# A change to a kernel

A Trainium2 kernel in raw Bass. Each change is traced through the code before it is run; then its result is given, and at the end why.

## The inputs

From the reference program:

~~~python
kernel_name = 'mk_perceiver_d2_seqx_r4_950e23'
~~~

The reference program's inputs, by name, type and shape:

~~~text
x: float32 [8, 64, 512]
ctx_512: float32 [8, 1601, 128]
L0_xattn_Wq: float32 [512, 512]
L0_xattn_Wkv_expand: float32 [1024, 128]
L0_xattn_Wout: float32 [512, 512]
L0_attn_w_qkv: float32 [512, 1536]
L0_attn_w_proj: float32 [512, 512]
L0_ffn_Wg: float32 [2, 512, 8]
L0_ffn_bg: float32 [2, 8]
L0_ffn_Wup: float32 [6, 512, 256]
L0_ffn_bup: float32 [6, 256]
L0_ffn_Wsw: float32 [6, 256, 256]
L0_ffn_bsw: float32 [6, 256]
L0_ffn_Wdn: float32 [6, 256, 512]
L0_ffn_bdn: float32 [6, 512]
L0_ffn_Wsu: float32 [512, 512]
L0_ffn_bsu: float32 [512]
L0_ffn_Wsa: float32 [256, 256]
L0_ffn_bsa: float32 [256]
L0_ffn_Wsd: float32 [512, 512]
L0_ffn_bsd: float32 [512]
L1_xattn_Wq: float32 [2048, 512]
L1_xattn_w_kc_q: float32 [16, 128, 384]
L1_xattn_w_kc_kv: float32 [16, 128, 128]
L1_xattn_W_qr: float32 [16, 384, 64]
L1_xattn_W_kr: float32 [16, 128, 64]
L1_xattn_Wo: float32 [512, 2048]
L1_attn_W_in: float32 [4384, 512]
L1_attn_conv_w: float32 [2304, 4]
L1_attn_conv_b: float32 [2304]
L1_attn_dt_bias: float32 [32]
L1_attn_A_log: float32 [32]
L1_attn_D_param: float32 [32]
L1_attn_norm_w: float32 [2048]
L1_attn_W_out: float32 [512, 2048]
L1_ffn_gate_w: float32 [512, 8]
L1_ffn_Wg: float32 [8, 512, 256]
L1_ffn_Wu: float32 [8, 512, 256]
L1_ffn_Wd: float32 [8, 256, 512]
L1_ffn_A: float32 [8, 512, 16]
L1_ffn_B: float32 [8, 16, 512]
~~~

## The kernel

This version passes the check below. Parts that the changes do not touch are left out, as marked.

~~~python
from contextlib import ExitStack
import numpy as np
import concourse.bass as bass
from concourse import mybir
F32 = mybir.dt.float32
F32R = mybir.dt.float32r
BF16 = mybir.dt.bfloat16
ALU = mybir.AluOpType
ACT = mybir.ActivationFunctionType
AX_X = mybir.AxisListType.X
P = 128
B, S, H = 8, 64, 512
T = B * S
FT = H // P
# ... lines 15 to 34 left out
    half = CHUNK // 2
# ... lines 36 to 57 left out
CONSTANTS, CONSTANT_COLS = offsets([
    ("ident", P), ("mean", P), ("rope", P), ("causal", S), ("upto", S), ("after", P),
# ... lines 60 to 69 left out
def shape_constants():
# ... lines 71 to 77 left out
    put("mean", np.full((P, P), 1.0 / H, np.float32))
# ... lines 79 to 101 left out
    put("lower", np.broadcast_to((e[None, :] < e[:, None]).astype(np.float32).reshape(1, -1), (P, NE * NE)))
# ... lines 103 to 112 left out
def lay_out(i):
# ... lines 114 to 211 left out
    every = lambda a: np.broadcast_to(a.reshape(1, -1), (P, a.size))
# ... lines 213 to 239 left out
def perceiver_stack(nc, x_in, ctx_first, ctx_in, weights, small_in, constants_in, rope_k_in, x_out):
    starts = plan_starts()
    last_stage = LAST_STAGE
    with ExitStack() as held:
        def sb(name, shape, dt=F32, scope=None):
            return (scope or held).enter_context(nc.sbuf_tensor(name, shape, dt))
        def sem(name):
            return held.enter_context(nc.semaphore(name))
# ... lines 248 to 253 left out
        mean_w = sb("mean_w", [P, P])
# ... lines 255 to 257 left out
        psum = held.enter_context(nc.psum_tensor("psum", [P, 8, 512], F32))
        def bank(k):
            return psum[:, k, :]
# ... lines 261 to 264 left out
        def over_batches(ap):
            return ap.unsqueeze(1).broadcast_to([P, B, S])
# ... lines 267 to 323 left out
        with ExitStack() as scope:
# ... lines 325 to 336 left out
            y_sum = sb("y_sum", [P, 2, T], F32, scope)
            y_sq = sb("y_sq", [P, 2, T], F32, scope)
            sq_sum = sb("sq_sum", [P, T], F32, scope)
            gated_pair = decay_in[:, :, :, :, :, :].rearrange("p b a g h t -> p (b a g h t)").rearrange(
                "p (k a t) -> p k a t", k=4, a=2)
        with ExitStack() as scope:
            ctx_pair = sb("ctx_pair", [P, 2, 2, T], F32R, scope)
            lat_pair = sb("lat_pair", [P, 2, 2, T], F32R, scope)
        ln_scope.close()
        with ExitStack() as scope:
            kv_t = sb("kv_t", [P, 2, 2, CTX + 1], F32R, scope)
            expo = sb("expo", [P, 2, 2, CTX + 1], F32, scope)
            expo_t = sb("expo_t", [P, 4, 2, 512], F32R, scope)
            out_c = sb("out_c", [P, 256], F32, scope)
            sb("clear_of_absorb_pair", [P, 4, 320], F32, scope)
            q_pair = sb("q_pair", [P, 2, 2, 256], F32R, scope)
            part_max = sb("part_max", [P, 2, 4], F32, scope)
            neg_m = sb("neg_m", [P, 2], F32, scope)
            part_sum = sb("part_sum", [P, 2, 2, 3], F32, scope)
            sums = sb("sums", [P, 2, 2], F32, scope)
            kv_pair = sb("kv_pair", [P, 2, 2, KT, CD], F32R, scope)
            rope_k = sb("rope_k", [P, 2, KT, CD], F32, scope)
            kv = sb("kv", [P, KT, CD], F32, scope)
            kv_turn = sb("kv_turn", [P, KT, CD], F32, scope)
            first_keys_raw = kv_turn[:, :, :].rearrange("p k d -> p (k d)")
        inputs_in, mean_set = sem("inputs_in"), sem("mean_set")
        tile_in = [sem("tile_in_0"), sem("tile_in_1"), sem("tile_in_2"), sem("tile_in_3")]
        smalls_in = sem("smalls_in")
        chunk_in = [sem("chunk_in_0"), sem("chunk_in_1")]
        quarter_in = [sem("quarter_in_0"), sem("quarter_in_1"), sem("quarter_in_2"), sem("quarter_in_3")]
        chunk_high = sem("chunk_high")
        chunk_split = sem("chunk_split")
# ... lines 369 to 375 stand in the diff
        ln_squared_late = sem("ln_squared_late")
        stored = sem("stored")
        v_done, keys_done = sem("v_done"), sem("keys_done")
        q_in, k_in, v_in = sem("q_in"), sem("k_in"), sem("v_in")
        qk_turned, rope_steps = sem("qk_turned"), sem("rope_steps")
        scores, maxed, shifted, expd = sem("scores"), sem("maxed"), sem("shifted"), sem("expd")
        prob_turned, prob_in = sem("prob_turned"), sem("prob_in")
        attended, heads_high, heads_low = sem("attended"), sem("heads_high"), sem("heads_low")
        out_done = sem("out_done")
        logits, logits_in = sem("logits"), sem("logits_in")
        gated, gate_exp = sem("gated"), sem("gate_exp")
        gate_step = sem("gate_step")
        rows_turned, rows_in = sem("rows_turned"), sem("rows_in")
        spread, spread_in = sem("spread"), sem("spread_in")
        first, second = sem("first"), sem("second")
        hid_in, hid_high, hid_low = sem("hid_in"), sem("hid_high"), sem("hid_low")
        silu_done, mid_step = sem("silu_done"), sem("mid_step")
        mid_high, mid_low = sem("mid_high"), sem("mid_low")
        lora_done, lora_in = sem("lora_done"), sem("lora_in")
        bias_set = sem("bias_set")
        mixed_out = sem("mixed_out")
        second_in, second_high, second_low = sem("second_in"), sem("second_high"), sem("second_low")
        x_kept = sem("x_kept")
        hk_done, hk_high, hk_low = sem("hk_done"), sem("hk_high"), sem("hk_low")
        absorb_high, absorb_low = sem("absorb_high"), sem("absorb_low")
        q_done = sem("q_done")
        heads_summed, inv_log, inverse, heads_scaled = sem("heads_summed"), sem("inv_log"), sem("inverse"), sem("heads_scaled")
        q_big = sem("q_big")
        q_by_cos, q_by_sin, q_rotated = sem("q_by_cos"), sem("q_by_sin"), sem("q_rotated")
# ... lines 405 to 481 left out
        def _(sp):
# ... lines 483 to 491 left out
            for region in REGIONS:
                if region[1] == starts["D1"] + 2:
                    stage, n0, at0, widths, reps = region
                    run_region(sp, (stage, n0, at0, widths, 1), load)
                    sp.wait_ge(x_ready, 4 * 3)
# ... lines 497 to 522 left out
            sp.wait_ge(x_ready, 4 * (STAGES.index(last_stage) + 1))
# ... lines 524 to 526 left out
        def _(pool):
# ... lines 528 to 538 left out
            def context_steps(b, buffer, reused):
# ... lines 540 to 550 left out
                pool.tensor_tensor(kv[:, :, :], kv[:, :, :], kv_turn[:, :, :], ALU.add).then_inc(kv_step, 1)
# ... lines 552 to 573 left out
            def first_context_steps():
                half = CD // 2
                pool.wait_ge(ctx_loaded, 16)
                for a, tiles in enumerate((slice(0, 7), slice(7, KT))):
# ... lines 578 to 586 left out
                    pool.tensor_tensor(kv[:, tiles, :], kv[:, tiles, :], kv_turn[:, tiles, :], ALU.add
# ... lines 588 to 605 left out
            def decays_low(i):
                upto = constant("upto").unsqueeze(1).unsqueeze(1).broadcast_to([P, 2, 4, S])
# ... lines 608 to 610 left out
                for half in range(2):
                    pool.tensor_tensor(decay_in[:, i % 2, 1, 2 * half:2 * half + 2, :, :], upto,
                                       a_low[:, 2 * half:2 * half + 2, 4 * i:4 * i + 4].unsqueeze(3)
                                       .broadcast_to([P, 2, 4, S]), ALU.mult).then_inc(decay_low, 1)
# ... lines 615 to 650 left out
                else:
                    steps = first_context_steps()
                    for head in range(reps):
                        run_region(pool, ("D1", n0 + 2 * head, at0 + head * sum(widths) * P, widths, 1), split)
                        if head == 2:
                            pool.wait_ge(tables_in, 16)
                        if 2 <= head < 12:
                            next(steps)
                if n0 + 3 != starts["D3"]:
                    continue
                for k in range(2):
                    pool.wait_ge(qu_high, k + 1)
                    pool.tensor_tensor(q_pair[:, k, 1, :], big[:, 256 * k:256 * k + 256],
                                       q_pair[:, k, 0, :].bitcast(F32), ALU.subtract).then_inc(qu_low, 1)
                for part in range(4):
                    first_keys_low(part)
                pool.wait_ge(keys_low, 4)
                whole(context_steps(1, 1, False))
                with pool.Fori(1, B // 2) as i:
                    for j in range(2):
                        whole(context_steps(2 * i + j, j, True))
        CB, DB, EB, FB = starts["C"], starts["D1"], starts["E"], starts["F"]
        D3B = starts["D3"]
        BB = starts["B"]
        A_OUT, B_OUT, E_OUT = 1 + FT, BB + 2 + FT, EB + 1 + IT
        SPREAD_0 = (0, GATED, 2 * GATED)
        GATE_STEPS = (16, 16, 19)
        GATE_0 = (0, 16, 32)
        GATE_SHIFTED = (4, 4, 2)
# ... lines 680 to 685 stand in the diff
            return BB + 2 + f if f else BB
        A_OUT_BANKS, B_OUT_BANKS = (3, 4, 5, 6), (0, 1, 3, 4)
        def attention_banks(u):
            return ((1, 2), (1, 2), (7, 0)) if u < FT else ((3, 4), (5, 6), (7, 2))
        ROW_CHUNKS = ((0, 400), (400, 400), (800, 400), (1200, 401))
        C_CHUNKS = 5 * NE
        def up_chunk(p, e, m):
            base = CB + C_CHUNKS * p
            if e < 3:
                return base + (((0, 1), (2, 4), (5, 7)), ((0, 1), (2, 3), (5, 6)))[p][e][m]
            return base + 5 * e - 4 + m
        def c_chunks(p, e):
            base = CB + C_CHUNKS * p
            sw = base + ((3, 6), (4, 7))[p][e] if e < 2 else base + 5 * e
            down = base + 5 * e + 8 if e < NE - 2 else base + 5 * NE - 4 + 2 * (e - NE + 2)
            return sw, down
        def turned_batch(i, k, last):
            return 2 * i + 1 if k < 3 else 2 * i + 2 if k in (4, 5, 6) and not last else None
        TURN_BANKS = (4, 5, 7)
        KEYS_BANK = 0
        FIRST_ROWS = {(0, 0): (1, 2, 0, 4), (0, 1): (5, 6, 7, 3)}
        def row_banks(unit, r):
            return FIRST_ROWS[unit, r] if isinstance(unit, int) and (unit, r) in FIRST_ROWS else (0, 1, 2, 3)
        def pair_bank(h):
            return 1 if h % 2 == 0 else 5
        def context_groups(k, last):
            order = [("exps", q) for q in range(3, 7)]
            if turned_batch(0, k, last) is not None:
                order = ([*order[:1], ("keys", 0), *order[1:]],
                         [*order[:1], ("keys", 1), order[1], ("keys", 2), *order[2:]],
                         [("keys", 3), *order])[k % 4]
            before = [("exps", q) for q in range(3)] + order
            return [(*g, TURN_BANKS[n % 3], before[n]) for n, g in enumerate(order)]
        def f_chunks(e):
            return (FB + 3 * e, FB + 3 * e + 1) if isinstance(e, int) and e < 2 else (FB + 3 * e + 1, FB + 3 * e + 2)
        HALVES = (slice(0, T // 2), slice(T // 2, T))
        def conv_bank(v, m):
            return m if v else 4 + m
        def runs(stage):
            return STAGES.index(stage) <= STAGES.index(last_stage)
        @block.tensor
        def _(pe):
            def product(out, w, act, start=False, stop=False):
                pe.matmul(out, w(0), act(0), start=start, stop=False)
                pe.matmul(out, w(0), act(1), start=False, stop=False)
                return pe.matmul(out, w(1), act(0), start=False, stop=stop)
            def tokens(pair, k):
                return lambda part: pair[:, part, k, :]
            def tile_of(slot, t):
                return lambda part: weight(slot, part, t)
            def chunk_ready(n):
                pe.wait_ge(chunk_split, n + 1)
            def open_sums():
                for m in range(FT):
                    pe.matmul(bank(4 + m), zero_b[:, 0:P], zero_b[:, :], start=True, stop=False)
# ... lines 741 to 752 stand in the diff
                else:
                    pe.wait_ge(ln_squared, 2 * k + 2 * min(k, 1) + 2 * half + pair + 1)
                for f in (2 * pair, 2 * pair + 1):
                    mm = pe.matmul(bank(LN_BANKS[k][1 + half])[:, 0:T // 2], mean_w[:, :], sq[:, f, HALVES[half]],
                                   start=f == 0, stop=f == FT - 1)
                if pair:
                    mm.then_inc(ln_var, 1)
            def layer_norm(k, first, meanwhile=None):
                if not k:
                    pe.wait_ge(mean_set, 1)
                means(k, range(first, FT))
                for half in range(2):
                    if k and not half:
                        keep_going(LN_BANKS[k][1], 6)
                    for pair in range(2):
                        square_sums(k, half, pair)
                if meanwhile is not None:
                    meanwhile()
            def half_tokens(half, f):
                return lambda part: xn[:, part, f, HALVES[half]]
            def normal_tiles(k, tiles):
                for group, (half, first_f, end_f) in enumerate(NORMAL_GROUPS):
                    pe.wait_ge(ln_high, 5 * k + group + 1)
                    for out, weights_of, _ in tiles:
                        for f in range(first_f, end_f):
                            w, act = weights_of(f), half_tokens(half, f)
                            pe.matmul(out[:, HALVES[half]], w(0), act(0), start=f == 0, stop=False)
                            pe.matmul(out[:, HALVES[half]], w(1), act(0), start=False, stop=False)
                    pe.wait_ge(ln_low, 5 * k + group + 1)
                    for out, weights_of, signal in tiles:
                        for f in range(first_f, end_f):
                            mm = pe.matmul(out[:, HALVES[half]], weights_of(f)(0), half_tokens(half, f)(1),
# ... lines 785 to 857 left out
            def out_products(n0, banks, units, tiles, heads):
                for k in heads:
                    pe.wait_ge(heads_low, 2 * (units - FT + k + 1))
                    for m in tiles:
                        product(bank(banks[m]), tile_of((n0 + m // 2) % 2, FT * (m % 2) + k), tokens(heads_out, k),
                                start=k == 0)
            def last_out_products(n0, banks, units, norm):
                for m in range(FT):
# ... lines 866 to 869 left out
                    product(bank(banks[m]), tile_of((n0 + m // 2) % 2, FT * (m % 2) + FT - 1), tokens(heads_out, FT - 1),
# ... lines 871 to 1079 left out
            if runs("D"):
# ... lines 1081 to 1157 left out
                def score_row(i, k, r, chunks=range(4)):
# ... lines 1159 to 1163 left out
                    banks = row_banks(unit, r)
                    for c in chunks:
                        if isinstance(unit, int) and (unit, r) == (1, 0):
                            pe.wait_ge(exp_done, 6 if c < 3 else 9)
                        elif banks == (0, 1, 2, 3):
# ... lines 1169 to 1173 left out
                        product(bank(banks[c])[:, 0:402],
# ... lines 1175 to 1187 left out
                def add_values(i, k, q):
                    unit, buffer = 8 * i + k, (k // 4) % 2
                    if q == 0:
# ... lines 1191 to 1194 left out
                        for r in range(2):
                            pe.transpose(bank(6)[:, 256 + P * r:256 + P * r + P],
                                         sums[:, 1, r:r + 1].broadcast_to([P, P]), constant("ident"))
                    pe.wait_ge(exp_t_low, 7 * unit + q + 1)
                    for t in range(2 * q, min(2 * q + 2, KT)):
                        rows = P if t < KT - 1 else LASTK
                        cols = slice((t % 2) * 256, (t % 2) * 256 + 256)
                        mm = product(bank(6)[:, 0:256],
                                     lambda part, t=t, rows=rows: kv_pair[0:rows, buffer, part, t, :],
                                     lambda part, rows=rows, cols=cols: expo_t[0:rows, q % 4, part, cols],
# ... lines 1205 to 1286 left out
            if runs("E"):
# ... lines 1288 to 1297 left out
                def state_scores():
                    pe.wait_ge(conv_silu, 2)
                    for g in range(G):
                        for half in range(2):
                            cols = slice((2 * g + half) * S, (2 * g + half + 1) * S)
                            mm = pe.matmul(bank(7)[half * S:(half + 1) * S, g * S:(g + 1) * S], bc_t[:, 0, cols],
                                           bc_t[:, 1, cols], start=True, stop=True)
# ... lines 1305 to 1330 left out
                def turn_inner(i):
# ... lines 1332 to 1334 left out
                    for m in range(2):
                        for g in range(G):
                            cols = slice(g * P, (g + 1) * P)
                            mm = pe.transpose(bank(4 + m)[:, cols], xs_t[:, i % 2, m, cols], constant("ident"))
# ... lines 1339 to 1352 left out
                def square_means():
                    pe.wait_ge(sq_added, IT)
                    pe.matmul(bank(4), constant("mean"), sq_sum[:, :], start=True, stop=True).then_inc(norm_sum, 1)
# ... lines 1356 to 1443 left out
        def _(act):
            def layer_norm(k):
                def squares(half, pair):
                    act.wait_ge(ln_centred, 4 * k + 2 * half + pair + 1)
                    act.activation(sq[:, 2 * pair:2 * pair + 2, HALVES[half]], xc[:, 2 * pair:2 * pair + 2, HALVES[half]],
                                   ACT.Square).then_inc(ln_squared, 1)
                def deviation(half):
                    cols = HALVES[half]
                    act.wait_ge(ln_var, 2 * k + half + 1)
                    act.activation(rstd[:, cols], bank(LN_BANKS[k][1 + half])[:, 0:T // 2], ACT.Ln, bias=eps[:, 0:1]
                                   ).then_inc(ln_log, 1)
                    act.wait_ge(ln_log, 2 * k + half + 1)
                    act.activation(rstd[:, cols], rstd[:, cols], ACT.Exp, scale=-0.5).then_inc(ln_rstd, 1)
                def high(group):
                    half, first, end = NORMAL_GROUPS[group]
                    act.wait_ge(ln_normal, 5 * k + group + 1)
                    act.copy(xn[:, 0, first:end, HALVES[half]], xc[:, first:end, HALVES[half]]).then_inc(ln_high, 1)
# ... lines 1461 to 1527 left out
            def spread_copies(p, experts, banks):
                for e in experts:
                    act.wait_ge(spread, SPREAD_0[p] + e + 1)
                    act.copy(wide_w[:, e, :], bank(banks[e])).then_inc(spread_in, 1)
# ... lines 1532 to 1586 left out
            if runs("D"):
# ... lines 1588 to 1639 left out
                def exps(i, k, r, step):
                    buffer = k % 2
                    banks = row_banks(8 * i + k, r)
                    if step == 0:
                        act.wait_ge(max_done, 2 * (8 * i + k) + r + 1)
                        act.activation(expo[:, buffer, r, 0:800].rearrange("p (c n) -> p c n", c=2),
                                       psum[:, banks[0]:banks[0] + 2, 0:400], ACT.Exp, bias=neg_m[:, r:r + 1],
                                       accum_out=part_sum[:, buffer, r, 0:1]).then_inc(exp_done, 1)
                    else:
                        at, width = ROW_CHUNKS[step + 1]
                        act.activation(expo[:, buffer, r, at:at + width], bank(banks[step + 1])[:, 0:width], ACT.Exp,
# ... lines 1651 to 1810 left out
                    gated_high(c)
                    if c < 7:
                        gated_squares(c - 1)
                    if c >= 6:
                        gated_squares(c)
                act.wait_ge(norm_sum, 1)
                act.activation(rstd[:, :], bank(4), ACT.Ln, bias=eps[:, 0:1], scale=H / INNER).then_inc(norm_log, 1)
                act.wait_ge(norm_log, 1)
                act.activation(rstd[:, :], rstd[:, :], ACT.Exp, scale=-0.5).then_inc(norm_inv, 1)
            if runs("F"):
                layer_norm(5)
                logits_copy(2)
                gate_exps(2)
                def silus_f(e):
                    for m in range(2):
                        act.wait_ge(first, e + 1) if m == 0 else act.wait_ge(chunk_used, f_chunks(e)[0] + 1)
                        act.activation(act_o[:, m, :], bank(m), ACT.Silu).then_inc(silu_done, 1)
                silus_f(0)
                act.wait_ge(chunk_used, FB + 3)
                act.copy(lora_h[:, :], bank(7)).then_inc(lora_in, 1)
                spread_copies(2, range(6), F_SPREAD_BANKS)
                act.wait_ge(mid_step, 4 * 2 * NE + 2)
                silus_f(1)
                spread_copies(2, range(6, NE), F_SPREAD_BANKS)
                with act.Fori(2, NE) as e:
                    act.wait_ge(mid_step, 4 * (2 * NE + e))
                    silus_f(e)
        @block.vector
        def _(dve):
            def low(out, value, high):
# ... lines 1841 to 1847 stand in the diff
                def late_squares():
                    dve.wait_ge(ln_centred, 4 * k + 4)
                    for pair in range(2):
                        tiles = xc[:, 2 * pair:2 * pair + 2, HALVES[1]]
                        dve.tensor_tensor(sq[:, 2 * pair:2 * pair + 2, HALVES[1]], tiles, tiles, ALU.mult
                                          ).then_inc(ln_squared_late, 1)
                def normalise(group):
                    half, first, end = NORMAL_GROUPS[group]
                    cols = HALVES[half]
                    dve.wait_ge(ln_rstd, 2 * k + half + 1)
                    tiles = xc[:, first:end, cols]
                    dve.tensor_tensor(tiles, tiles, rstd[:, cols].unsqueeze(1).broadcast_to([P, end - first, T // 2]),
                                      ALU.mult).then_inc(ln_normal, 1)
                def normal_low(group):
                    half, first, end = NORMAL_GROUPS[group]
# ... lines 1863 to 1869 stand in the diff
                    late_squares()
                if meanwhile is not None:
                    meanwhile()
                normalise(0)
                normalise(1)
                for group in range(5):
# ... lines 1876 to 1889 stand in the diff
            dve.memset(mean_w[:, :], 1.0 / H).then_inc(mean_set, 1)
            def first_inputs():
                dve.wait_ge(inputs_in, 16)
                dve.tensor_copy(first_pair[:, 0, :], first_raw[:, :]).then_inc(setup, 1)
                dve.wait_ge(setup, 3)
                low(first_pair[:, 1, :], first_raw[:, :], first_pair[:, 0, :]).then_inc(setup, 1)
                dve.wait_ge(smalls_in, 32)
                dve.tensor_copy(ident_b[:, :], constant("ident")).then_inc(setup, 1)
                dve.tensor_copy(mask_b[:, :, :], constant("causal").unsqueeze(1).broadcast_to([P, 4, S])).then_inc(setup, 1)
                for n, name in enumerate(("c_gate", "f_gate")):
                    w = small_at(name).rearrange("p (n k e) -> p n k e", k=FT, e=NE)
                    high, rest = (gate_w[:, part, 2 * n:2 * n + (2, 1)[n], :, :] for part in range(2))
                    dve.tensor_copy(high, w).then_inc(setup, 1)
                    dve.wait_ge(setup, 7 + 2 * n)
                    low(rest, w, high).then_inc(setup, 1)
            def rope_parts(f):
                for side, (out, raw) in enumerate(((q_t[:, :], q_raw), (k_t[:, 0, :], k_raw))):
                    dve.wait_ge(chunk_used, b_chunk(f) + 1) if side else dve.wait_ge(q_done, f + 1)
                    if f:
                        dve.wait_ge(scores, FT + f)
                    for to, table in ((out, "cos_b"), (raw[:, :], "sin_b")):
                        dve.tensor_tensor(by_batch(to), by_batch(bank(side)), over_batches(constant(table)),
                                          ALU.mult).then_inc(rope_steps, 1)
            def rope_sums(f):
                for side, out in enumerate((q_t[:, :], k_t[:, 0, :])):
                    dve.wait_ge(qk_turned, 2 * f + side + 1)
                    dve.tensor_tensor(out, out, bank(side), ALU.add).then_inc(rope_steps, 1)
            def attention_shifts(u):
                dve.wait_ge(scores, u + 1)
                score_blocks = [psum[:, 3 + 2 * pair:5 + 2 * pair, 0:4 * S].rearrange("p h (c k) -> p h c k", k=S)
# ... lines 1920 to 1923 left out
                for pair in range(2):
                    heads = slice(2 * pair, 2 * pair + 2)
                    dve.wait_ge(maxed, 2 * u + pair + 1)
                    dve.tensor_tensor(prob[:, u % 2, heads, :, :], score_blocks[pair],
                                      neg_max[:, heads, :].unsqueeze(3).broadcast_to([P, 2, 4, S]), ALU.add
# ... lines 1929 to 1974 left out
            def bcast(ap):
                return ap.broadcast_to([P, G, NE])
            def take_top(value, count, weights_in):
                theirs = gate_p[:, value, :, :].unsqueeze(2).broadcast_to([P, G, NE, NE])
                own = gate_s[:, value, :, :].unsqueeze(3).broadcast_to([P, G, NE, NE])
# ... lines 1980 to 1982 left out
                step(dve.tensor_tensor(ties_s[:, :, :, :], pairs_p[:, 1, :, :, :],
                                       lower.unsqueeze(1).broadcast_to([P, G, NE, NE]), ALU.mult))
                step(dve.tensor_tensor(pairs_p[:, 0, :, :, :], pairs_p[:, 0, :, :, :], ties_s[:, :, :, :], ALU.add))
                step(dve.tensor_reduce(gate_p[:, 3, :, :], pairs_p[:, 0, :, :, :], AX_X, ALU.add))
# ... lines 1987 to 1996 left out
            def gate_c(p):
# ... lines 1998 to 2001 left out
                over_tokens = bias.unsqueeze(1).broadcast_to([P, G, NE])
                step(dve.tensor_tensor(gate_p[:, 0, :, :], logit_p, over_tokens, ALU.add))
                step(dve.tensor_reduce(gate_col[:, 0, :, :], gate_p[:, 0, :, :], AX_X, ALU.max))
                step(dve.tensor_tensor(gate_s[:, 0, :, :], logit_p, over_tokens, ALU.add))
# ... lines 2006 to 2008 left out
                step(dve.tensor_reduce(gate_col[:, 1, :, :], gate_p[:, 4, :, :], AX_X, ALU.add))
                step(dve.reciprocal(gate_col[:, 2, :, :], gate_col[:, 1, :, :]))
                step(dve.tensor_tensor(gate_p[:, 5, :, 0:GATED], gate_p[:, 4, :, 0:GATED],
                                       gate_col[:, 2, :, :].broadcast_to([P, G, GATED]), ALU.mult))
                split_weights()
            def gate_f():
# ... lines 2015 to 2018 left out
                step(dve.tensor_reduce(gate_col[:, 1, :, :], gate_p[:, 2, :, :], AX_X, ALU.add))
# ... lines 2020 to 2024 left out
                step(dve.tensor_reduce(sum_p, gate_p[:, 4, :, :], AX_X, ALU.add))
# ... lines 2026 to 2083 left out
            if runs("C"):
                layer_norm(2)
                bias_in = small_at("c_down_bias", W_ROWS)
                select_in()
                dve.tensor_copy(bias_r[:, :], bias_in).then_inc(bias_set, 1)
                dve.wait_ge(bias_set, 1)
                low(bias_r[64:W_ROWS, :], bias_in[64:W_ROWS, :], bias_r[64:W_ROWS, :])
                dve.memset(wide_w[:, GATED:NE, :], 1.0)
                for p in range(2):
                    hidden_low(p, 0)
                    gate_c(p)
                    products_c(p, 0)
                    rows_copy(p)
                    hidden_low(p, 1)
                    weighted_c(p, 0)
                    middle_low(p, 0)
                    for e in range(1, NE):
                        products_c(p, e)
                        weighted_c(p, e)
                        if e < NE - 1:
                            hidden_low(p, e + 1)
                        middle_low(p, e)
                        if p and e == 2:
                            for m in range(FT):
                                dve.tensor_tensor(x[:, m, :], x[:, m, :], xc[:, m, :], ALU.add).then_inc(x_kept, 1)
                    last_chunk = CB + C_CHUNKS * (p + 1) - 1
                    for m in range(FT):
                        sum_ready(p, m, last_chunk)
                        if p == 0:
                            dve.tensor_tensor(sq[:, m, :], xc[:, m, :], bank(4 + m), ALU.add).then_inc(second_in, 1)
                            if m:
                                dve.wait_ge(second_high, m)
# ... lines 2116 to 2122 stand in the diff
            if runs("D"):
                layer_norm(3)
                cos_q = constant("cos_q").rearrange("p (k s) -> p k s", k=QT)
                sin_q = constant("sin_q").rearrange("p (k s) -> p k s", k=QT)
                def states_low(h):
                    dve.wait_ge(hk_high, h + 1)
                    low(hk_pair[:, h % 2, 1, :], bank(6 if h == 1 else 0), hk_pair[:, h % 2, 0, :]).then_inc(hk_low, 1)
                def absorb_lows(h):
                    dve.wait_ge(absorb_high, h + 1)
                    low(absorb_pair[:, h % 2, 1, :], bank(4)[:, 0:QT * P], absorb_pair[:, h % 2, 0, :]
                        ).then_inc(absorb_low, 1)
                def two_tiles(ap):
                    return ap.rearrange("p k (b s) -> p k b s", s=S)
                def two_tables(ap):
                    return ap[:, 0:2, :].unsqueeze(2).broadcast_to([P, 2, B, S])
                def pair_by_sin(h):
                    dve.wait_ge(q_big, h + 1)
                    if h:
                        dve.wait_ge(q_rotated, QT * h - 1)
                    dve.tensor_tensor(two_tiles(by_sin[:, 0:2, :]), two_tiles(psum[:, pair_bank(h):pair_bank(h) + 2, :]), two_tables(sin_q),
                                      ALU.mult).then_inc(q_by_sin, 1)
                def pair_by_cos(h):
                    dve.wait_ge(q_by_sin, 2 * h + 1)
                    dve.tensor_tensor(two_tiles(psum[:, pair_bank(h):pair_bank(h) + 2, :]), two_tiles(psum[:, pair_bank(h):pair_bank(h) + 2, :]), two_tables(cos_q),
                                      ALU.mult).then_inc(q_by_cos, 1)
                def last_by_sin(h):
                    dve.wait_ge(chunk_used, DB + 2 * h + 3)
                    if h:
                        dve.wait_ge(q_rotated, QT * h)
                    dve.tensor_tensor(by_batch(by_sin[:, 2, :]), by_batch(bank(4)),
# ... lines 2153 to 2156 left out
                def rotated(h, k):
# ... lines 2158 to 2160 left out
                    dve.tensor_tensor(tile, tile, by_sin[:, (1, 0, 2)[k], :], ALU.add).then_inc(q_rotated, 1)
# ... lines 2162 to 2198 left out
                def half_max(i, k, r, half):
                    row = 2 * (8 * i + k) + r
                    banks = row_banks(8 * i + k, r)
                    first = banks[2 * half]
                    dve.wait_ge(scored, 4 * row + 2 * half + 2)
                    if banks[2 * half + 1] == first + 1:
                        dve.tensor_reduce(part_max[:, r, half:half + 1], psum[:, first:first + 2, 0:402],
                                          mybir.AxisListType.XY, ALU.max).then_inc(max_part, 1)
                    else:
                        dve.tensor_reduce(part_max[:, r, 2:3], bank(banks[3])[:, 0:402], AX_X, ALU.max)
# ... lines 2209 to 2215 left out
                def row_scales(i, k):
                    unit = 8 * i + k
                    dve.wait_ge(exp_done, 6 * unit + 9)
                    dve.tensor_reduce(sums[:, 0, :], part_sum[:, k % 2, :, :], AX_X, ALU.add).then_inc(summed, 1)
# ... lines 2220 to 2257 left out
                        dve.tensor_tensor(big[:, bass.ds(256 * unit, 256)], out_c[:, :], bank(6)[:, 256:512],
                                          ALU.mult).then_inc(context_done, 1)
                dve.sem_inc(context_done, 1)
                for unit, r in ((0, 0), (0, 1), (1, 0)):
                    half_max(0, unit, r, 0)
                    row_max(0, unit, r)
                    if r == 1:
                        row_scales(0, 0)
                for q in range(2):
                    exp_t_in(0, 0, q, TURN_BANKS[q])
                for i in range(B // 2 - 1):
                    units(i, False)
                units(B // 2 - 1, True)
                def head_context(h, buffer):
                    dve.wait_ge(ctx_high, h + 1)
                    dve.tensor_tensor(by_batch(ctx_pair[:, buffer, 1, :]),
                                      big[:, :].rearrange("p (b c) -> p b c", b=B)[:, :, bass.ds(h * S, S)],
                                      by_batch(ctx_pair[:, buffer, 0, :]).bitcast(F32), ALU.subtract
                                      ).then_inc(ctx_low, 1)
                def latents_in(h, buffer):
                    dve.wait_ge(lat_high, h + 1)
                    low(lat_pair[:, buffer, 1, :], bank(buffer), lat_pair[:, buffer, 0, :]).then_inc(lat_low, 1)
                head_context(0, 0)
                head_context(1, 1)
                with dve.Fori(0, XH // 2 - 1) as i:
                    for j in range(2):
                        latents_in(2 * i + j, j)
                        head_context(2 * i + j + 2, j)
                for j in range(2):
# ... lines 2287 to 2293 stand in the diff
                def convolve(v, tile, m):
                    acc = by_batch(conv_acc[:, m, :])
                    for t in range(CONV_K - 1):
                        if t == 0:
                            dve.wait_ge(conv_last, 2 * v + m + 1)
                        else:
                            dve.wait_ge(conv_step, 6 * v + 3 * m + t)
                        w = CONV_K * (tile + m) + t
                        late = CONV_K - 1 - t
                        dve.scalar_tensor_tensor(out=acc[:, :, late:], in0=by_batch(bank(conv_bank(v, m)))[:, :, 0:S - late],
                                                 scalar=conv_w[:, w:w + 1], in1=acc[:, :, late:], op0=ALU.mult, op1=ALU.add
                                                 ).then_inc(conv_step, 1)
                def heads(ap):
                    return ap.rearrange("p (g h) -> p g h", h=MH)
                dt, a = heads(dt_s[:, 0, :]), heads(dt_s[:, 1, :])
                dve.tensor_copy(after_r[:, :], constant("after"))
                convolve(0, IT, 0)
                dve.wait_ge(dt_done, 1)
                dve.tensor_tensor(dt, heads(bank(2)[:, 0:G * MH]), small_at("dt_bias").unsqueeze(1).broadcast_to([P, G, MH]),
                                  ALU.add).then_inc(dt_step, 1)
                dve.wait_ge(dt_step, 1)
                dve.tensor_scalar(dt_s[:, 1, :], dt_s[:, 0, :], 0.0, None, ALU.max).then_inc(dt_step, 1)
                dve.scalar_tensor_tensor(out=dt_s[:, 2, :], in0=dt_s[:, 0, :], scalar=-1.0, in1=dt_s[:, 0, :],
                                         op0=ALU.mult, op1=ALU.min).then_inc(dt_step, 1)
                convolve(0, IT, 1)
                dve.wait_ge(dt_exp, 2)
                dve.wait_ge(dt_step, 3)
                dve.tensor_tensor(dt_s[:, 0, :], dt_s[:, 1, :], dt_s[:, 4, :], ALU.add).then_inc(dt_step, 1)
                dve.wait_ge(dt_step, 4)
                dve.wait_ge(a_exp, 1)
                dve.scalar_tensor_tensor(out=a, in0=dt, scalar=-1.0, in1=exp_a[:, :].unsqueeze(1).broadcast_to([P, G, MH]),
# ... lines 2325 to 2329 left out
                def decays(i):
                    upto = constant("upto").unsqueeze(1).unsqueeze(1).broadcast_to([P, 2, 4, S])
# ... lines 2332 to 2334 left out
                    for half in range(2):
                        dve.tensor_tensor(decay_in[:, i % 2, 0, 2 * half:2 * half + 2, :, :], upto,
                                          a_high[:, 2 * half:2 * half + 2, 4 * i:4 * i + 4].unsqueeze(3)
                                          .broadcast_to([P, 2, 4, S]), ALU.mult).then_inc(decay_ready, 1)
                def mixes(i):
                    if i:
                        dve.wait_ge(y_done, i)
                    for half in range(2):
                        dve.wait_ge(decay_exp, 2 * i + half + 1)
                        dve.tensor_tensor(mix[:, 2 * half:2 * half + 2, :, :],
                                          bank(6 + half).rearrange("p (g h t) -> p g h t", g=2, h=4),
                                          g_mask[:, 2 * half:2 * half + 2, :].unsqueeze(2).broadcast_to([P, 2, 4, S]),
                                          ALU.mult).then_inc(mixed, 1)
                def inner_by_dt(i):
                    dve.wait_ge(xs_turned, i + 1)
                    for m in range(2):
                        dve.tensor_tensor(xdt[:, :, 2 * m:2 * m + 2, :],
                                          bank(4 + m).rearrange("p (g h d) -> p g h d", g=G, h=2),
                                          dt[:, :, 4 * i + 2 * m:4 * i + 2 * m + 2].unsqueeze(3)
                                          .broadcast_to([P, G, 2, MP]), ALU.mult).then_inc(xdt_ready, 1)
                def halves(ap):
                    return ap.rearrange("p (g e t) -> p e g t", e=2, t=S)
                def outputs(i):
                    y = [psum[:, 4:6, G * S * m:G * S * (m + 1)].rearrange("p e (g t) -> p e g t", t=S) for m in range(2)]
                    dve.wait_ge(y_done, i + 1)
                    for m in range(2):
                        for half in range(2):
                            sums = bank(4 + half)[:, G * S * m:G * S * (m + 1)].rearrange("p (g t) -> p g t", t=S)
                            dve.scalar_tensor_tensor(out=sums, in0=by_parity(xs_t[:, i % 2, m, :], half),
                                                     scalar=small_at("skip")[:, 2 * i + m:2 * i + m + 1], in1=sums,
                                                     op0=ALU.mult, op1=ALU.add).then_inc(y_added, 1)
# ... lines 2366 to 2373 left out
                dve.tensor_tensor(g_mask[:, :, :], bank(7)[:, 0:G * S].rearrange("p (g t) -> p g t", g=G),
                                  constant("upto").unsqueeze(1).broadcast_to([P, G, S]), ALU.mult).then_inc(g_masked, 1)
# ... lines 2376 to 2397 left out
                def squares_added(c):
                    for kk in range(2):
                        tile = 2 * c + kk
                        dve.wait_ge(y_squared, tile + 1)
                        if tile == 0:
                            dve.tensor_copy(sq_sum[:, :], y_sq[:, 0, :]).then_inc(sq_added, 1)
                        else:
                            dve.wait_ge(sq_added, tile)
                            square = bank(4 + kk) if c >= 2 else y_sq[:, kk, :]
                            dve.tensor_tensor(sq_sum[:, :], sq_sum[:, :], square, ALU.add).then_inc(sq_added, 1)
                gated_low(0)
                outputs(IT // 2 - 2)
                gated_low(1)
                squares_added(0)
                inner_by_dt(IT // 2 - 1)
                mixes(IT // 2 - 1)
                gated_low(2)
                squares_added(1)
                outputs(IT // 2 - 1)
                for c in range(3, 8):
                    gated_low(c)
                    if c < 7:
                        squares_added(c - 1)
                    if c >= 6:
                        squares_added(c)
                dve.wait_ge(norm_inv, 1)
                for m in range(FT):
                    dve.wait_ge(e_out, m + 1) if m < FT - 1 else dve.wait_ge(chunk_used, E_OUT + 8)
                    if m >= 2:
# ... lines 2427 to 2433 stand in the diff
                dve.tensor_copy(select_lora_r[:, :], constant("select_lora", 32 + NE))
                gate_f()
                rows_copy(2)
                products_f(0)
                dve.wait_ge(lora_in, 1)
                dve.wait_ge(lora_done, 1)
                dve.tensor_tensor(lora_w[:, :], lora_h[:, :], bank(4), ALU.mult).then_inc(lora_in, 1)
                dve.wait_ge(spread_in, SPREAD_0[2] + 1)
                middle(0)
                dve.wait_ge(lora_in, 2)
                dve.tensor_copy(lora_pair[:, 0, :], lora_w[:, :]).then_inc(lora_in, 1)
                dve.wait_ge(lora_in, 3)
                low(lora_pair[:, 1, :], lora_w[:, :], lora_pair[:, 0, :]).then_inc(lora_in, 1)
                def expert_f(e):
                    products_f(e)
                    middle(e, f_chunks(e)[1] + (2 if isinstance(e, int) else 1))
                dve.wait_ge(spread_in, SPREAD_0[2] + 2)
                expert_f(1)
                dve.wait_ge(spread_in, SPREAD_0[2] + NE)
                with dve.Fori(2, NE) as e:
                    dve.wait_ge(second, 2 * NE + e + 1)
# ... lines 2455 to 2461 stand in the diff
    import concourse.bacc as bacc
    from concourse.bass_utils import run_bass_kernel_spmd
    nc = bacc.Bacc("TRN2", target_bir_lowering=False, num_devices=1)
    arrays = lay_out({name: np.asarray(a) for name, a in inputs.items()})
    order = ("x", "ctx_first", "ctx", "weights", "small", "constants", "rope_k")
    args = [nc.dram_tensor(f"in_{name}", arrays[name].shape, F32, kind="ExternalInput").ap() for name in order]
    out = nc.dram_tensor("out", (P, FT, T), F32, kind="ExternalOutput").ap()
    perceiver_stack(nc, *args, out)
    r = run_bass_kernel_spmd(nc, [{f"in_{name}": arrays[name] for name in order}], core_ids=[0])
    return np.ascontiguousarray(r.results[0]["out"].transpose(2, 1, 0).reshape(B, S, H))
~~~

## The check

Each version is built for the chip and then run in the instruction-level simulator with its race detector on. The run must end, and the outputs must be finite and agree with the reference within bounds. A version can fail by a data race, a semaphore race, a deadlock, NaN or inf, wrong values, a read of memory that it has not written, or a refusal by the build. The simulator fills memory that was never written with NaN and refuses most reads of bytes that still belong to an earlier tile.

## Change 1, to the kernel above

~~~diff
--- before.py
+++ after.py
@@ -369,7 +369,7 @@
         pool_started = sem("pool_started")
         chunk_used = sem("chunk_used")
         setup = sem("setup")
-        x_ready = sem("x_ready")
+        x_ready, x_late = sem("x_ready"), sem("x_late")
         ln_mean, ln_centred, ln_squared, ln_var = sem("ln_mean"), sem("ln_centred"), sem("ln_squared"), sem("ln_var")
         ln_log, ln_rstd, ln_normal = sem("ln_log"), sem("ln_rstd"), sem("ln_normal")
         ln_high, ln_low = sem("ln_high"), sem("ln_low")
@@ -680,6 +680,7 @@
         EARLY_BANKS = ((7, 1), (7, 6))
         C_SPREAD_BANKS = (5, 6, 4, 7, 5, 6)
         F_SPREAD_BANKS = (6, 7, 5, 6, 7, 5, 6, 7)
+        LATE_MEAN_BANKS = (5, 7, 2, 2, 2, 6)
         NORMAL_GROUPS = ((0, 0, 1), (0, 1, 2), (0, 2, 4), (1, 0, 2), (1, 2, 4))
         LN_BANKS = ((6, 4, 5), (1, 2, 7), (6, 7, 2)) + ((0, 1, 2),) * 3
         def b_chunk(f):
@@ -741,12 +742,18 @@
             def keep_going(k_bank, products):
                 for _ in range(products):
                     pe.matmul(bank(k_bank), zero_b[:, 0:P], zero_b[:, :], start=True, stop=True)
+            def mean_banks(k):
+                return LN_BANKS[k][0], LATE_MEAN_BANKS[k]
             def means(k, tiles):
                 for f in tiles:
                     pe.wait_ge(x_ready, 4 * (k - 1) + f + 1) if k else pe.wait_ge(tile_in[f], 16)
-                    mm = pe.matmul(bank(LN_BANKS[k][0]), mean_w[:, :], x[:, f, :], start=f == 0, stop=f == FT - 1)
-                if f == FT - 1:
-                    mm.then_inc(ln_mean, 1)
+                    for half in range(2):
+                        if half and k and f == FT - 1:
+                            pe.wait_ge(x_late, k)
+                        mm = pe.matmul(bank(mean_banks(k)[half])[:, HALVES[half]], mean_w[:, :], x[:, f, HALVES[half]],
+                                       start=f == 0, stop=f == FT - 1)
+                        if f == FT - 1:
+                            mm.then_inc(ln_mean, 1)
             def square_sums(k, half, pair):
                 if half and k:
                     pe.wait_ge(ln_squared_late, 2 * (k - 1) + pair + 1)
@@ -1841,7 +1848,8 @@
                 return dve.tensor_tensor(out, value, high.bitcast(F32), ALU.subtract)
             def layer_norm(k, meanwhile=None):
                 def centre(half):
-                    mean = bank(LN_BANKS[k][0])[:, HALVES[half]].unsqueeze(1).broadcast_to([P, 2, T // 2])
+                    dve.wait_ge(ln_mean, 2 * k + half + 1)
+                    mean = bank((LN_BANKS[k][0], LATE_MEAN_BANKS[k])[half])[:, HALVES[half]].unsqueeze(1).broadcast_to([P, 2, T // 2])
                     for pair in range(2):
                         dve.tensor_tensor(xc[:, 2 * pair:2 * pair + 2, HALVES[half]], x[:, 2 * pair:2 * pair + 2, HALVES[half]],
                                           mean, ALU.subtract).then_inc(ln_centred, 1)
@@ -1863,7 +1871,6 @@
                     dve.wait_ge(ln_high, 5 * k + group + 1)
                     low(xn[:, 1, first:end, HALVES[half]], xc[:, first:end, HALVES[half]],
                         xn[:, 0, first:end, HALVES[half]]).then_inc(ln_low, 1)
-                dve.wait_ge(ln_mean, k + 1)
                 centre(0)
                 centre(1)
                 if k:
@@ -1876,14 +1883,20 @@
                     normal_low(group)
                     if group < 3:
                         normalise(group + 2)
-            def add_tile(m, k):
-                dve.tensor_tensor(x[:, m, :], x[:, m, :], bank(k), ALU.add).then_inc(x_ready, 1)
+            def add_tile(m, addend, halved=False):
+                if not halved:
+                    dve.tensor_tensor(x[:, m, :], x[:, m, :], addend, ALU.add).then_inc(x_ready, 1)
+                    return
+                for half in range(2):
+                    cols = HALVES[half]
+                    dve.tensor_tensor(x[:, m, cols], x[:, m, cols], addend[:, cols], ALU.add
+                                      ).then_inc(x_late if half else x_ready, 1)
             def add_projection(stage, n0, banks):
                 for c in range(2):
                     dve.wait_ge(out_done, 2 * stage + c + 1)
-                    add_tile(2 * c, banks[2 * c])
+                    add_tile(2 * c, bank(banks[2 * c]))
                     dve.wait_ge(chunk_used, n0 + c + 1)
-                    add_tile(2 * c + 1, banks[2 * c + 1])
+                    add_tile(2 * c + 1, bank(banks[2 * c + 1]), c == 1)
             dve.memset(zero_b[:, :], 0.0).then_inc(setup, 1)
             dve.memset(eps[:, :], 1e-5).then_inc(setup, 1)
             dve.memset(ones[:, :], 1.0)
@@ -2116,7 +2129,7 @@
                                 low(xn[:, 1, m - 1, :], sq[:, m - 1, :], xn[:, 0, m - 1, :]).then_inc(second_low, 1)
                         else:
                             dve.wait_ge(x_kept, m + 1)
-                            add_tile(m, 4 + m)
+                            add_tile(m, bank(4 + m), m == FT - 1)
                     if p == 0:
                         dve.wait_ge(second_high, FT)
                         low(xn[:, 1, FT - 1, :], sq[:, FT - 1, :], xn[:, 0, FT - 1, :]).then_inc(second_low, 1)
@@ -2287,7 +2300,7 @@
                     latents_in(XH - 2 + j, j)
                 for m in range(FT):
                     dve.wait_ge(d_out, m + 1) if m < FT - 1 else dve.wait_ge(chunk_used, D3B + XH + 1)
-                    add_tile(m, 4 + m)
+                    add_tile(m, bank(4 + m), m == FT - 1)
             if runs("E"):
                 layer_norm(4)
                 conv_w = small_at("conv_w")
@@ -2427,7 +2440,7 @@
                         dve.wait_ge(x_ready, 4 * 4 + m - 1)
                     dve.tensor_tensor(y_sum[:, m % 2, :], bank(m), rstd[:, :], ALU.mult).then_inc(e_scaled, 1)
                     dve.wait_ge(e_scaled, m + 1)
-                    dve.tensor_tensor(x[:, m, :], x[:, m, :], y_sum[:, m % 2, :], ALU.add).then_inc(x_ready, 1)
+                    add_tile(m, y_sum[:, m % 2, :], m == FT - 1)
             if runs("F"):
                 layer_norm(5)
                 select_in()
@@ -2455,7 +2468,7 @@
                     expert_f(e)
                 for m in range(FT):
                     sum_ready(2, m, FB + 25)
-                    add_tile(m, 4 + m)
+                    add_tile(m, bank(4 + m))
 STAGES = ("A", "B", "C", "D", "E", "F")
 LAST_STAGE = "F"
 def kernel(**inputs):
~~~

### Trace

1. Hunks in order.
- Adds semaphore `x_late`.
- Adds `LATE_MEAN_BANKS = (5, 7, 2, 2, 2, 6)`, one PSUM bank per norm.
- `means`: each tile's mean matmul becomes two of 256 columns, half 0 to `LN_BANKS[k][0]`, half 1 to the late bank at columns 256:512. The last tile's half 1 waits on `x_late`. `ln_mean` rises twice per norm.
- `centre(half)`: waits `2 * k + half + 1` on `ln_mean` and picks the bank by half. The common wait `k + 1` goes.
- `add_tile`: takes an AP. When halved it issues two 256-column adds, half 0 raising `x_ready`, half 1 raising `x_late`.
- Callers: the last tile is halved after A, B, C, D and E. F stays whole. E now uses `add_tile` with `y_sum[:, m % 2, :]`.

2. Do the counts balance? `ln_mean` gains 2 per norm: k=0 reaches 1 and 2, k=1 reaches 3 and 4, k=5 reaches 11 and 12. The waits `2k + half + 1` ask for exactly these. Both increments come from PE in issue order, and matmuls complete in program order, so the first value belongs to half 0.

3. Does `x_late` supply enough? `add_projection` passes `c == 1` for tile 3, giving 1 after A and 2 after B. C (only p == 1 reaches `add_tile`) gives 3, D gives 4, E gives 5. PE waits for `x_late >= k` with k = 1..5. For k=0 the guard `half and k` skips it and `tile_in[f]` covers the whole tile. No deadlock comes from here.

4. Does `x_ready` still total 4 per stage? Three whole tiles plus half 0 of tile 3 give 4. Norm k=1 waits 1, 2, 3, 4, and k=5 waits 17..20. The store waits 24, and F adds whole tiles, so it cannot leave before a late half. SP's wait at 12 now passes with C's final half-add possibly pending. That add touches only `x[:, 3, 256:512]` and bank 7. What SP loads next is left out.

5. Is the E replacement the same arithmetic? The old line added `y_sum[:, m % 2, :]` to `x[:, m, :]`. The halved form slices `addend[:, cols]` on a [P, 512] AP, a legal SBUF operand for VectorE. The wait `e_scaled, m + 1` stays in front. For m=2 the reuse of `y_sum` slot 0 waits `x_ready` 17, and for m=3 slot 1 waits 18. Tiles 0 and 1 are whole, so both waits still mean a finished read.

6. Do the interleaved halves break accumulation? For each k the two groups are open together. The Trainium skill's PSUM page says a starting matmul clears written bits over its whole 2 KiB bank in the written quadrants, so two open groups in one bank would damage each other. The pairs are (6,5), (1,7), (6,2), (0,2), (0,2), (0,6), always different banks. Each group starts at f=0 and stops at f=3, so the sums are right.

7. Are the late banks clear of the adds that feed them? For k=1, A's sums are in (3,4,5,6) and the late mean is in 7. For k=2, B's are in (0,1,3,4) and late is 2. For k=3 and 4, the adds read 4..7 and late is 2. For k=5, E's products are in 0..3. The first late matmul would come while bank 2 is still to be read, but late is 6, so it misses them. Early bank 0 is written after `x_ready` 17, which follows the DVE read of bank 0. Some other earlier readers of banks 6 and 7 are in left-out lines.

8. Late bank against variance banks. Variance of half 1 goes to `bank(LN_BANKS[k][1 + half])[:, 0:T // 2]`, i.e. `LN_BANKS[k][2]`: 5, 7, 2, 2, 2, 2. The late mean uses 5, 7, 2, 2, 2, 6. So for k=0..4 both share a bank, mean in columns 256:512 and variance in 0:256. Columns do not overlap, yet PE may be writing while DVE still reads the mean. Which wait separates them?

9. Take k=3. `square_sums(3, 1, 0)` waits `ln_squared_late >= 5`. DVE raises that in `late_squares`, after `dve.wait_ge(ln_centred, 4 * k + 4)` = 16, which is the last centring op. All reads of bank 2's mean are complete before PE writes there. The same holds for k=1, 2 and 4.

10. Take k=0. `if half and k` is false, so the else branch applies: `ln_squared, 2 * k + 2 * min(k, 1) + 2 * half + pair + 1`. For half 1, pair 0 this is 3. `ln_squared` rises from ACT's `squares(half, pair)`, which waits `ln_centred, 4 * k + 2 * half + pair + 1` = 3 for (1, 0). `late_squares` does not run for k=0.

11. DVE order at k=0: `centre(0)` raises `ln_centred` to 1, 2 reading bank 6. `centre(1)` raises it to 3 for pair 0 and 4 for pair 1, both reading bank 5, columns 256:512. After 3, ACT squares (1, 0) and PE may issue the matmul for f=0 into `bank(5)[:, 0:256]` with `start=True`. The fourth DVE op, reading bank 5, is ordered before that matmul by nothing: its `ln_centred` = 4 is asked only by ACT's square of (1, 1), whose `ln_squared` 4 PE waits for only at pair 1, after the two pair-0 matmuls (f=0 and 1).

12. Could another wait close it? Earlier PE waits are `ln_squared` 1 and 2 for half 0, which need only `ln_centred` 1 and 2. `keep_going` is skipped at k=0. ACT's `deviation(0)`, wherever it stands, waits on PE's `ln_var` and its own `ln_log`, not on DVE. `meanwhile` comes after the square sums. Before the change both centrings read bank 6 while variance used 4 and 5, so this pair did not exist.

13. Does a disjoint column range excuse it? The PSUM page says TensorE writing and VectorE reading the same bank and quadrant at once collide whether they touch the same bytes or disjoint columns, and must be guarded by bank. All 128 partitions are used by both, so every quadrant meets. The values themselves would stay finite and right in a byte-exact model, so only a bank-level race check reports it.

14. Forecast. Counts, shapes, data and accumulation hold. The first norm has PE's half-1 pair-0 square sums in bank 5 unordered with DVE's last centring read of bank 5. This comes at the start of the kernel. A data race of the bank-conflict kind is expected, with the doubt being whether the detector counts disjoint columns of one bank.

Verdict before the run: it fails with a data race (chance of passing: 29 in 100).

### Result

The version failed with a data race.

~~~text
PsumBankConflict: PSUM bank conflict (core 0): PE WRITE(psum) and the earlier DVE READ(psum) both use PSUM bank 5, partitions 0-31, and nothing orders them: the earlier instruction is DVE instruction #8 and engine PE is only synchronized with DVE instructions through #7.
Prior Instruction I-11061 : DVE TensorTensor out=[dt.float32@xc_set+1280:[[2048, 128], [512, 2], [1, 256]]] in=[dt.float32@x_set+1280:[[2048, 128], [512, 2], [1, 256]], dt.float32@psum_set+2816:[[4096, 128], [0, 2], [1, 256]]] op=AluOpType.subtract  update:S[ln_centred]++1
Current Instruction I-1740 :  PE Matmult wait:S[ln_squared]>=3 out=[dt.float32@psum_set+2560:[[4096, 128], [1, 256]]] in=[dt.float32@sq_set+256:[[2048, 128], [1, 256]], dt.float32@mean_w_set:[[128, 128], [1, 128]]] start_tensor_calc=True stop_tensor_calc=False tile_size=(128, 128) tile_position=(0, 0) 
~~~

## Trying a fix

Steps 10 to 12 found it. DVE instruction #8 is `centre(1)`'s last subtract, reading bank 5; PE's `ln_squared` >= 3 covers DVE only through #7. A repair can hold that matmul until `ln_centred` is 4; no bank need move. Other norms have `late_squares` or bank 6.

~~~diff
--- before.py
+++ after.py
@@ -759,4 +759,6 @@
                     pe.wait_ge(ln_squared_late, 2 * (k - 1) + pair + 1)
                 else:
+                    if half:
+                        pe.wait_ge(ln_centred, 4)
                     pe.wait_ge(ln_squared, 2 * k + 2 * min(k, 1) + 2 * half + pair + 1)
                 for f in (2 * pair, 2 * pair + 1):
~~~

The else branch has `half` set only at k=0, so PE now waits for all four centring reads before it writes bank 5. DVE's `centre` waits only on `ln_mean`, already issued by PE, so no cycle forms. Later `ln_centred` increments follow the counted four on DVE, which makes the wait safe. The remaining risk is a later conflict in a left-out line, above all an earlier reader of late bank 2, 6 or 7. Chance of passing: 77 in 100.

The patched version passed the check.

The run confirms that waiting for `ln_centred` 4 orders the shared bank at k=0, and that no conflict feared in left-out lines was reported; the patched version was not run on a chip. The patch cures the fault and keeps the whole change. It gives up the overlap of the fourth centring with PE's half-1 pair-0 square sums. At pair 1 the wait adds nothing, since `ln_squared` 4 already implies it. The printed code shows no other fault to mend.

## Why change 1 failed

The deciding rule is the Trainium skill's PSUM page: two engines that access one bank and quadrant at the same time collide even at disjoint columns. Before the change both centrings read bank 6, while the variances went to 4 and 5, so no order between them was needed. By that page an overlap on a chip raises `PSUM_COLLISION` (status 1004), and colliding reads mostly return wrong data. That would harm a run whenever the two overlap in time; not run on a chip.

The trace in hindsight. The forecast was right. Steps 10 and 11 decided it, and both hold. Step 14's open doubt, whether the checker counts disjoint columns of one bank, is settled: it does. Step 4 (what SP loads after 12), step 7 (other readers of banks 6 and 7) and step 12 (where `deviation(0)` stands) touched left-out lines. The patched version keeps every late bank: the shared ones of k=1 to 4 from step 9, bank 6 at k=5 from step 7, and bank 5 at k=0, now behind a wait. Under the simulator those raised no objection. No second fault showed.

To carry over. When a PSUM result moves into a bank that another result already uses, check by bank and 32-partition quadrant, not by column, that waits keep any two engines' accesses there apart, reads as well as writes. Do it separately for each iteration whose waits take a different branch.
